# A change to a kernel

A Trainium2 kernel in Tile. Each change is traced through the code before it is run; then its result is given, and at the end why.

## The inputs

From the reference program:

~~~python
kernel_name = 'mk_prb_d4_jaxref_r8_3b6b15'
~~~

The reference program's inputs, by name, type and shape:

~~~text
L0_attn_x: float32 [4, 1024, 128]
L0_attn_Wk: float32 [128, 128]
L0_attn_Wv: float32 [128, 128]
L0_attn_Wq: float32 [128, 128]
L0_attn_Wout: float32 [128, 128]
L0_attn_W0: float32 [128, 128]
L0_attn_W1: float32 [128, 128]
L0_attn_Wg_decay: float32 [1, 128]
L0_attn_bg_decay: float32 [1]
L0_attn_Wg_lr: float32 [1, 128]
L0_attn_bg_lr: float32 [1]
L0_attn_Wg_mom: float32 [1, 128]
L0_attn_bg_mom: float32 [1]
L0_ffn_w12: float32 [8, 512, 128]
L0_ffn_w3: float32 [8, 128, 256]
L0_ffn_gate_w: float32 [8, 128]
L1_attn_Wq: float32 [128, 128]
L1_attn_bq: float32 [128]
L1_attn_Wk: float32 [128, 128]
L1_attn_bk: float32 [128]
L1_attn_Wv: float32 [128, 128]
L1_attn_bv: float32 [128]
L1_attn_Wo: float32 [128, 128]
L1_attn_bo: float32 [128]
L1_ffn_w_gate: int32 [384, 128]
L1_ffn_w_up: int32 [384, 128]
L1_ffn_w_down: int32 [128, 384]
L2_attn_ln_g: float32 [128]
L2_attn_ln_b: float32 [128]
L2_attn_mix_w: float32 [128, 1, 3]
L2_attn_mix_b: float32 [128]
L2_attn_Wi: float32 [128, 128]
L2_attn_bi: float32 [128]
L2_attn_Wsin: float32 [128, 32]
L2_attn_bsin: float32 [32]
L2_attn_Wd: float32 [128, 32]
L2_attn_bd: float32 [32]
L2_attn_Wsel: float32 [128, 32]
L2_attn_bsel: float32 [32]
L2_attn_Wso: float32 [32, 128]
L2_attn_bso: float32 [128]
L2_attn_Wg: float32 [128, 128]
L2_attn_bg: float32 [128]
L2_attn_Wout: float32 [128, 128]
L2_attn_bout: float32 [128]
L2_ffn_w_gate: int32 [384, 128]
L2_ffn_w_up: int32 [384, 128]
L2_ffn_w_down: int32 [128, 384]
L3_attn_pos_phases: float32 [2048, 128]
L3_attn_Wpv: float32 [128, 128]
L3_attn_bpv: float32 [128]
L3_attn_Wk: float32 [128, 128]
L3_attn_bk: float32 [128]
L3_attn_Wkv: float32 [128, 128]
L3_attn_bkv: float32 [128]
L3_attn_Wg1: float32 [256, 128]
L3_attn_bg1: float32 [128]
L3_attn_Wg2: float32 [128, 1]
L3_attn_bg2: float32 [1]
L3_attn_Wb1: float32 [128, 64]
L3_attn_bb1: float32 [64]
L3_attn_Wb2: float32 [64, 2]
L3_attn_bb2: float32 [2]
L3_attn_ln_g: float32 [128]
L3_attn_ln_b: float32 [128]
L3_attn_Wo: float32 [128, 128]
L3_attn_bo: float32 [128]
L3_ffn_w_gate: float32 [352, 128]
L3_ffn_w_up: float32 [352, 128]
L3_ffn_w_down: float32 [128, 352]
~~~

## The kernel

This version passes the check below.

~~~python
import math
from contextlib import ExitStack
import concourse.bass as bass
import concourse.tile as tile
from concourse import mybir
from concourse.masks import make_identity, make_upper_triangular
from concourse._compat import with_exitstack
F32 = mybir.dt.float32
I32 = mybir.dt.int32
AF = mybir.ActivationFunctionType
ALU = mybir.AluOpType
AX = mybir.AxisListType
P = 128
D = 128
B = 4
L = 1024
NT = L // P
NTT = B * NT
TB = 512
NBLK = B * L // TB
E = 8
HM = 256
HID = 384
NHC = HID // P
SD = 32
I3 = 352
W3P = 88
QB = 16
LN_EPS = 1e-5
GRAD_SCALE = 2.0 / 512.0
ERR_CLIP = 5.0
DEQ = 1.0 / 127.0
RSQRT_D = 1.0 / math.sqrt(D)
PI = math.pi
SIN_MAX = 3.1415925
ROUND_MAGIC = 12582912.0
C1 = 6.28125
C2 = 0.00193500518798828125
C3 = 2.0 * PI - C1 - C2
TWO_PI_HI = 6.2831854820251465
TWO_PI_LO = 2.0 * PI - TWO_PI_HI
W0_COLS = [("Wk", 128), ("WkT", 128), ("W0T", 128), ("WvT", 128), ("W1", 128), ("W1T", 128),
           ("Wq", 128), ("WoutT", 128), ("WgT", 3), ("gate_wT", E)]
W1_COLS = [("WqT", 128), ("WkvT", 256), ("WoT", 128), ("bq", 1)]
W2_COLS = [("Wi", 128), ("Wg", 128), ("Wout", 128), ("Wsin", SD), ("Wd", SD), ("Wsel", SD),
           ("Wso", 128), ("ln_g", 1), ("ln_b", 1), ("mix_w", 3), ("mix_b", 1), ("bi", 1),
           ("bg", 1), ("bso", 1), ("bsin", 1), ("bd", 1), ("bsel", 1)]
W3_COLS = [("Wpv", 128), ("Wkv", 128), ("Wk", 128), ("Wg1a", 128), ("Wg1b", 128), ("Wb1", 64),
           ("Wo", 128), ("Wg2", 1), ("Wb2", 2), ("bg1", 1), ("bb1", 1), ("ln_g", 1), ("ln_b", 1)]
ROW_COLS = [("bg0", 3), ("bkv1", 256), ("bo1", 128), ("bout2", 128), ("bpvkv3", 256),
            ("bk3", 128), ("bo3", 128), ("bg23", 1), ("bb23", 2)]
def _width(cols):
    return sum(n for _, n in cols)
def _cut(t, cols):
    out, at = {}, 0
    for name, n in cols:
        out[name] = t[:, at : at + n]
        at += n
    return out
@with_exitstack
def decoder4_kernel(
    ctx: ExitStack,
    tc: tile.TileContext,
    x_in: bass.AP,
    w0: bass.AP,
    w12T: bass.AP,
    w3T: bass.AP,
    w1: bass.AP,
    wgu1: bass.AP,
    wd1: bass.AP,
    w2: bass.AP,
    wgu2: bass.AP,
    wd2: bass.AP,
    w3: bass.AP,
    phases: bass.AP,
    wgate3: bass.AP,
    wup3: bass.AP,
    wdown3: bass.AP,
    rows: bass.AP,
    out: bass.AP,
):
    nc = tc.nc
    V, S, G, T = nc.vector, nc.scalar, nc.gpsimd, nc.tensor
    const = ctx.enter_context(tc.tile_pool(name="const", bufs=1))
    state = ctx.enter_context(tc.tile_pool(name="state", bufs=1))
    small = ctx.enter_context(tc.tile_pool(name="small", bufs=2))
    psum = ctx.enter_context(tc.tile_pool(name="psum", bufs=6, space=bass.MemoryType.PSUM))
    psacc = ctx.enter_context(tc.tile_pool(name="psacc", bufs=2, space=bass.MemoryType.PSUM))
    n_ps = [0]
    def ps(name="ps"):
        n_ps[0] += 1
        return psum.tile([P, 512], F32, tag="ps", name=f"{name}_{n_ps[0]}")
    x = []
    for b in range(B):
        xb = state.tile([P, NT, D], F32, tag=f"x{b}", name=f"x{b}")
        nc.sync.dma_start(out=xb, in_=x_in[b].rearrange("(j p) d -> p j d", p=P))
        x.append(xb)
    l0 = ExitStack()
    l0w = l0.enter_context(tc.tile_pool(name="l0w", bufs=1))
    l0p = l0.enter_context(tc.tile_pool(name="l0p", bufs=2))
    w0_sb = l0w.tile([P, _width(W0_COLS)], F32, tag="w0", name="w0_sb")
    G.dma_start(out=w0_sb, in_=w0)
    W0 = _cut(w0_sb, W0_COLS)
    rows_sb = const.tile([P, _width(ROW_COLS)], F32, tag="rows", name="rows_sb")
    G.dma_start(out=rows_sb, in_=rows.partition_broadcast(P))
    R = _cut(rows_sb, ROW_COLS)
    w12_sb = l0w.tile([P, E, 2 * HM], F32, tag="w12", name="w12_sb")
    nc.sync.dma_start(out=w12_sb.rearrange("p e h -> p (e h)"), in_=w12T)
    w3e_sb = l0w.tile([P, E, 2, D], F32, tag="w3e", name="w3e_sb")
    nc.sync.dma_start(out=w3e_sb.rearrange("p e c d -> p (e c d)"), in_=w3T)
    ident = const.tile([P, P], F32, tag="ident", name="ident")
    make_identity(nc, ident)
    ones = const.tile([P, P], F32, tag="ones", name="ones")
    G.memset(ones, 1.0)
    tri = const.tile([P, P], F32, tag="tri", name="tri")
    make_upper_triangular(nc, tri, val=1.0, diag=True)
    tri_s = const.tile([P, P], F32, tag="tri_s", name="tri_s")
    make_upper_triangular(nc, tri_s, val=1.0, diag=False)
    eps_c = const.tile([P, 1], F32, tag="eps", name="eps_c")
    G.memset(eps_c, LN_EPS)
    hpi_c = const.tile([P, 1], F32, tag="hpi", name="hpi_c")
    G.memset(hpi_c, PI / 2.0)
    w1_sb = const.tile([P, _width(W1_COLS)], F32, tag="w1", name="w1_sb")
    G.dma_start(out=w1_sb, in_=w1)
    W1 = _cut(w1_sb, W1_COLS)
    w2_sb = const.tile([P, _width(W2_COLS)], F32, tag="w2", name="w2_sb")
    G.dma_start(out=w2_sb, in_=w2)
    W2 = _cut(w2_sb, W2_COLS)
    w3_sb = const.tile([P, _width(W3_COLS)], F32, tag="w3", name="w3_sb")
    G.dma_start(out=w3_sb, in_=w3)
    W3 = _cut(w3_sb, W3_COLS)
    ffn_i, ffn_w = [], []
    for i, (gu, dn) in enumerate(((wgu1, wd1), (wgu2, wd2))):
        gui = l0w.tile([P, 2 * HID], I32, tag=f"gui{i}", name=f"gui{i}")
        nc.sync.dma_start(out=gui, in_=gu)
        dni = l0w.tile([P, NHC * D], I32, tag=f"dni{i}", name=f"dni{i}")
        nc.sync.dma_start(out=dni, in_=dn)
        ffn_i.append((gui, dni))
    xn = [state.tile([P, NT, D], F32, tag=f"xn{b}", name=f"xn{b}") for b in range(B)]
    xnT = [state.tile([P, L + 2], F32, tag=f"xnT{b}", name=f"xnT{b}") for b in range(B)]
    for b in range(B):
        G.memset(xnT[b][:, 0:1], 0.0)
        G.memset(xnT[b][:, L + 1 : L + 2], 0.0)
    def blk(t, i):
        c = 1 + (i % 2) * TB
        return t[i // 2][:, c : c + TB]
    def layernorm(src, dst):
        st = small.tile([P, NT, 6], F32, tag="ln_st", name="ln_st")
        mv = small.tile([P, NT, 2], F32, tag="ln_mv", name="ln_mv")
        for j in range(NT):
            V.bn_stats(st[:, j, :], src[:, j, :])
        for j in range(NT):
            V.bn_aggr(mv[:, j, :], st[:, j, :])
        rstd = small.tile([P, NT], F32, tag="ln_rstd", name="ln_rstd")
        S.activation(rstd, mv[:, :, 1], AF.Sqrt, bias=eps_c)
        V.reciprocal(rstd, rstd)
        for j in range(NT):
            V.tensor_scalar(
                dst[:, j, :], src[:, j, :], mv[:, j, 0:1], rstd[:, j : j + 1],
                ALU.subtract, ALU.mult,
            )
    def to_features(src, dst, g=None, bias=None):
        for h in range(2):
            pt = ps("pt")
            for j in range(4):
                T.transpose(pt[:, j * P : (j + 1) * P], src[:, 4 * h + j, :], ident)
            cols = dst[:, 1 + h * TB : 1 + (h + 1) * TB]
            if g is None:
                S.copy(cols, pt)
            else:
                S.activation(cols, pt, AF.Identity, bias=bias, scale=g)
    def mm(o, lhsT, rhs, start=True, stop=True):
        T.matmul(o, lhsT, rhs, start=start, stop=stop)
    def prologue():
        for b in range(B):
            layernorm(x[b], xn[b])
        for b in range(B):
            to_features(xn[b], xnT[b])
    def add_psum(i, p):
        h = (i % 2) * 4
        xv = x[i // 2][:, h : h + 4, :].rearrange("p j d -> p (j d)")
        V.tensor_tensor(xv, p, xv, ALU.add)
    def add_row(b, row, also=None):
        if also is not None:
            G.tensor_tensor(x[b], x[b], also, ALU.add)
        G.tensor_tensor(x[b], x[b], row.unsqueeze(1).to_broadcast([P, NT, D]), ALU.add)
    def ffn(guf, dnf, pool):
        for i in range(NBLK):
            xT = blk(xnT, i)
            hid = pool.tile([P, NHC, TB], F32, tag="ffn_hid", name="ffn_hid")
            for c in range(NHC):
                pg, pu = ps("pg"), ps("pu")
                mm(pg, guf[:, 0, c, :], xT)
                mm(pu, guf[:, 1, c, :], xT)
                sg = pool.tile([P, TB], F32, tag="ffn_sg", name="ffn_sg")
                S.activation(sg, pg, AF.Silu)
                V.tensor_tensor(hid[:, c, :], sg, pu, ALU.mult)
            po = ps("po")
            for j in range(4):
                for c in range(NHC):
                    mm(po[:, j * D : (j + 1) * D], hid[:, c, j * P : (j + 1) * P], dnf[:, c, :],
                       c == 0, c == NHC - 1)
            add_psum(i, po)
    def fp4(pool, dst, src, np_, n, tag):
        s3 = src.rearrange("p (n k) -> p n k", k=QB)
        d3 = dst.rearrange("p (n k) -> p n k", k=QB)
        def bc(t):
            return t[:np_, :].unsqueeze(2).to_broadcast([np_, n, QB])
        sc_ = pool.tile([P, n], F32, tag=f"{tag}_sc", name=f"{tag}_sc")
        V.tensor_reduce(sc_[:np_, :], s3, AX.X, ALU.max, apply_absolute_value=True)
        V.tensor_scalar(sc_[:np_, :], sc_[:np_, :], 1.0 / 6.0, 1e-12, ALU.mult, ALU.max)
        rs = pool.tile([P, n], F32, tag=f"{tag}_rs", name=f"{tag}_rs")
        V.reciprocal(rs[:np_, :], sc_[:np_, :])
        V.tensor_scalar(sc_[:np_, :], sc_[:np_, :], 0.5, None, ALU.mult)
        v_ = pool.tile([P, n * QB], F32, tag=f"{tag}_v", name=f"{tag}_v", bufs=1)
        v = v_[:np_, :]
        V.tensor_tensor(v.rearrange("p (n k) -> p n k", k=QB), s3, bc(rs), ALU.mult)
        S.activation(v, v, AF.Abs)
        sg_ = pool.tile([P, n * QB], F32, tag=f"{tag}_sg", name=f"{tag}_sg", bufs=1)
        sg = sg_[:np_, :]
        S.activation(sg, src, AF.Sign)
        c_ = pool.tile([P, n * QB], F32, tag=f"{tag}_c", name=f"{tag}_c", bufs=1)
        c = c_[:np_, :]
        V.tensor_scalar(c, v, 5.0, 2.0, ALU.is_gt, ALU.mult)
        V.scalar_tensor_tensor(c, v, 3.5, c, ALU.is_gt, ALU.add)
        V.scalar_tensor_tensor(c, v, 2.5, c, ALU.is_gt, ALU.add)
        V.tensor_scalar(c, c, 2.0, None, ALU.mult)
        for mid in (1.75, 1.25, 0.75, 0.25):
            V.scalar_tensor_tensor(c, v, mid, c, ALU.is_gt, ALU.add)
        V.tensor_tensor(c.rearrange("p (n k) -> p n k", k=QB),
                        c.rearrange("p (n k) -> p n k", k=QB), bc(sc_), ALU.mult)
        G.tensor_tensor(d3, c.rearrange("p (n k) -> p n k", k=QB),
                        sg.rearrange("p (n k) -> p n k", k=QB), ALU.mult)
    prologue()
    psc = ps("psc")
    for t in range(NTT):
        b, j = divmod(t, NT)
        mm(psc[:, t * E : (t + 1) * E], xnT[b][:, 1 + j * P : 1 + (j + 1) * P], W0["gate_wT"])
    NS = NTT * E
    def l0t(tag, n=NS):
        return l0w.tile([P, n], F32, tag=tag, name=tag)
    def by_e(t):
        return t.rearrange("p (t e) -> p t e", e=E)
    def over_e(t):
        return t.unsqueeze(2).to_broadcast([P, NTT, E])
    rank = l0w.tile([P, E], F32, tag="rank", name="rank")
    for e in range(E):
        G.memset(rank[:, e : e + 1], float(E - e))
    sc = l0t("sc")
    V.tensor_copy(sc, psc[:, :NS])
    best, hot = [], []
    for n in range(2):
        m = l0t(f"m{n}", NTT)
        V.tensor_reduce(m, by_e(sc), AX.X, ALU.max)
        w = l0t("w")
        V.tensor_tensor(by_e(w), by_e(sc), over_e(m), ALU.is_equal)
        V.tensor_tensor(by_e(w), by_e(w), rank.unsqueeze(1).to_broadcast([P, NTT, E]), ALU.mult)
        k = l0t("k", NTT)
        V.tensor_reduce(k, by_e(w), AX.X, ALU.max)
        oh = l0t(f"oh{n}")
        V.tensor_tensor(by_e(oh), by_e(w), over_e(k), ALU.is_equal)
        if n == 0:
            V.scalar_tensor_tensor(sc, oh, -3.0e38, sc, ALU.mult, ALU.add)
        best.append(m)
        hot.append(oh)
    e2 = l0t("e2", NTT)
    V.tensor_tensor(e2, best[1], best[0], ALU.subtract)
    S.activation(e2, e2, AF.Exp)
    p1 = l0t("p1", NTT)
    V.tensor_scalar(p1, e2, 1.0, None, ALU.add)
    V.reciprocal(p1, p1)
    p2 = l0t("p2", NTT)
    V.tensor_tensor(p2, e2, p1, ALU.mult)
    probs = l0t("probs")
    V.tensor_tensor(by_e(hot[0]), by_e(hot[0]), over_e(p1), ALU.mult)
    V.tensor_tensor(by_e(hot[1]), by_e(hot[1]), over_e(p2), ALU.mult)
    V.tensor_tensor(probs, hot[0], hot[1], ALU.add)
    tok_sum = l0w.tile([P, B], F32, tag="tok_sum", name="tok_sum")
    for b in range(B):
        V.tensor_reduce(tok_sum[:, b : b + 1], xnT[b][:, 1 : L + 1], AX.X, ALU.add)
    mean_c = l0w.tile([P, 1], F32, tag="mean_c", name="mean_c")
    V.tensor_reduce(mean_c, tok_sum, AX.X, ALU.add)
    mean_b = l0w.tile([P, P], F32, tag="mean_b", name="mean_b")
    V.tensor_scalar(mean_b, ones, mean_c, 1.0 / (B * L), ALU.mult, ALU.mult)
    pgt = ps("pgt")
    mm(pgt[:, 0:3], mean_b, W0["WgT"])
    gates = l0w.tile([P, 3], F32, tag="gates", name="gates")
    V.tensor_tensor(gates, pgt[:, 0:3], R["bg0"], ALU.add)
    S.activation(gates, gates, AF.Tanh, scale=0.5)
    V.tensor_scalar(gates, gates, 0.5, 0.5, ALU.mult, ALU.add)
    keep = l0w.tile([P, 1], F32, tag="keep", name="keep")
    V.tensor_scalar(keep, gates[:, 0:1], -1.0, 1.0, ALU.mult, ALU.add)
    nlr = l0w.tile([P, 1], F32, tag="nlr", name="nlr")
    V.tensor_scalar(nlr, gates[:, 1:2], -1.0, None, ALU.mult)
    mom0 = l0w.tile([P, 1], F32, tag="mom0", name="mom0")
    V.tensor_scalar(mom0, gates[:, 2:3], 0.0, None, ALU.mult)
    nWvT = l0w.tile([P, P], F32, tag="nWvT", name="nWvT")
    V.tensor_scalar(nWvT, W0["WvT"], -1.0, None, ALU.mult)
    pk = ps("pk")
    mm(pk[:, :P], W0["Wk"], W0["W0T"])
    WkW0 = l0w.tile([P, P], F32, tag="WkW0", name="WkW0")
    V.tensor_copy(WkW0, pk[:, :P])
    g1_ps = psacc.tile([P, 512], F32, tag="acc", name="g1_ps")
    g0_ps = psacc.tile([P, 512], F32, tag="acc", name="g0_ps")
    for i in range(NBLK):
        xT = blk(xnT, i)
        pp = ps("pp")
        mm(pp, WkW0, xT)
        s = l0p.tile([P, TB], F32, tag="s", name="s")
        S.activation(s, pp, AF.Tanh, scale=0.5)
        V.tensor_scalar(s, s, 0.5, 0.5, ALU.mult, ALU.add)
        a1 = l0p.tile([P, TB], F32, tag="a1", name="a1")
        V.tensor_tensor(a1, s, pp, ALU.mult)
        pe = ps("pe")
        mm(pe, nWvT, xT, True, False)
        mm(pe, W0["W1T"], a1, False, True)
        er = l0p.tile([P, TB], F32, tag="er", name="er")
        V.tensor_scalar(er, pe, ERR_CLIP, -ERR_CLIP, ALU.min, ALU.max)
        pd = ps("pd")
        mm(pd, W0["W1"], er)
        sp = l0p.tile([P, TB], F32, tag="sp", name="sp")
        V.scalar_tensor_tensor(sp, s, 1.0, a1, ALU.subtract, ALU.mult)
        G.tensor_tensor(sp, s, sp, ALU.subtract)
        d1 = l0p.tile([P, TB], F32, tag="d1", name="d1")
        V.tensor_tensor(d1, sp, pd, ALU.mult)
        tok = {}
        for nm, src in (("a1", a1), ("er", er), ("d1", d1)):
            pt = ps("ptk")
            for j in range(4):
                T.transpose(pt[:, j * P : (j + 1) * P], src[:, j * P : (j + 1) * P], ident)
            tt = l0p.tile([P, 4, P], F32, tag=f"{nm}_tok", name=f"{nm}_tok")
            S.copy(tt.rearrange("p j d -> p (j d)"), pt)
            tok[nm] = tt
        for j in range(4):
            first, last = i == 0 and j == 0, i == NBLK - 1 and j == 3
            mm(g1_ps[:, :P], tok["er"][:, j, :], tok["a1"][:, j, :], first, last)
            mm(g0_ps[:, :P], xn[i // 2][:, (i % 2) * 4 + j, :], tok["d1"][:, j, :], first, last)
    def stepped(w, g_ps, name):
        c = l0w.tile([P, P], F32, tag=f"{name}_c", name=f"{name}_c")
        V.tensor_scalar(c, g_ps, GRAD_SCALE, 1.0, ALU.mult, ALU.min)
        V.tensor_scalar(c, c, -1.0, None, ALU.max)
        V.tensor_scalar(c, c, nlr, mom0, ALU.mult, ALU.add)
        n = l0w.tile([P, P], F32, tag=name, name=name)
        V.scalar_tensor_tensor(n, w, keep, c, ALU.mult, ALU.add)
        return n
    W1n = stepped(W0["W1"], g1_ps[:, :P], "W1n")
    g0x = l0w.tile([P, P], F32, tag="g0x", name="g0x")
    V.tensor_copy(g0x, g0_ps[:, :P])
    pg0 = ps("pg0")
    mm(pg0[:, :P], W0["WkT"], g0x)
    W0nT = stepped(W0["W0T"], pg0[:, :P], "W0nT")
    pn = ps("pn")
    mm(pn[:, :P], W0["Wq"], W0nT)
    WqW0n = l0w.tile([P, P], F32, tag="WqW0n", name="WqW0n")
    V.tensor_copy(WqW0n, pn[:, :P])
    pm = ps("pm")
    mm(pm[:, :P], W1n, W0["WoutT"])
    W1nWo = l0w.tile([P, P], F32, tag="W1nWo", name="W1nWo")
    V.tensor_copy(W1nWo, pm[:, :P])
    for i, (gui, dni) in enumerate(ffn_i):
        guf = const.tile([P, 2, NHC, P], F32, tag=f"guf{i}", name=f"guf{i}")
        V.tensor_scalar(guf.rearrange("p a c h -> p (a c h)"), gui, DEQ, None, ALU.mult)
        dnf = const.tile([P, NHC, D], F32, tag=f"dnf{i}", name=f"dnf{i}")
        V.tensor_scalar(dnf.rearrange("p c d -> p (c d)"), dni, DEQ, None, ALU.mult)
        ffn_w.append((guf, dnf))
    chunks = [(0, 128), (128, 128), (256, 96)]
    PCS = const.tile([P, NT, 2, D], F32, tag="PCS", name="PCS")
    wq_T = const.tile([P, 2, I3], F32, tag="wq_T", name="wq_T")
    wd_T = const.tile([P, 3, D], F32, tag="wd_T", name="wd_T")
    with tc.tile_pool(name="prep", bufs=1) as prep:
        ph = prep.tile([P, NT, D], F32, tag="ph", name="ph")
        nc.sync.dma_start(out=ph, in_=phases.rearrange("(j p) d -> p j d", p=P))
        kr = prep.tile([P, NT, D], F32, tag="kr", name="kr")
        for consts in ((C1, C2, C3), (TWO_PI_HI, TWO_PI_LO)):
            V.tensor_scalar(kr, ph, 1.0 / (2.0 * PI), ROUND_MAGIC, ALU.mult, ALU.add)
            V.tensor_scalar(kr, kr, -ROUND_MAGIC, None, ALU.add)
            for cst in consts:
                V.scalar_tensor_tensor(ph, kr, -cst, ph, ALU.mult, ALU.add)
        V.tensor_scalar(ph, ph, SIN_MAX, -SIN_MAX, ALU.min, ALU.max)
        S.activation(PCS[:, :, 1, :], ph, AF.Sin)
        S.activation(ph, ph, AF.Abs)
        S.activation(PCS[:, :, 0, :], ph, AF.Sin, bias=hpi_c, scale=-1.0)
        for a, src in enumerate((wgate3, wup3)):
            wn = prep.tile([W3P, 4, D], F32, tag="wn", name="wn")
            nc.sync.dma_start(out=wn, in_=src.rearrange("(c p) d -> p c d", p=W3P))
            wn2 = wn.rearrange("p c d -> p (c d)")
            fp4(prep, wn2, wn2, W3P, 4 * D // QB, "qw")
            pt = ps("ptw")
            for c in range(4):
                T.transpose(pt[:, c * W3P : (c + 1) * W3P], wn[:, c, :], ident[:W3P, :W3P])
            S.copy(wq_T[:, a, :], pt[:, :I3])
        wdn = prep.tile([P, I3], F32, tag="wdn", name="wdn")
        nc.sync.dma_start(out=wdn, in_=wdown3)
        fp4(prep, wdn, wdn, P, I3 // QB, "qd")
        pt = ps("ptd")
        for c, (o, n) in enumerate(chunks):
            T.transpose(pt[:n, c * P : c * P + P], wdn[:, o : o + n], ident)
        for c, (o, n) in enumerate(chunks):
            S.copy(wd_T[:n, c, :], pt[:n, c * P : c * P + P])
    for i in range(NBLK):
        xT = blk(xnT, i)
        for e in range(E):
            hid = l0p.tile([P, 2, TB], F32, tag="moe_hid", name="moe_hid")
            for c in range(2):
                ph1, ph2 = ps("ph1"), ps("ph2")
                mm(ph1, w12_sb[:, e, c * P : (c + 1) * P], xT)
                mm(ph2, w12_sb[:, e, HM + c * P : HM + (c + 1) * P], xT)
                sg = l0p.tile([P, TB], F32, tag="moe_sg", name="moe_sg")
                S.activation(sg, ph1, AF.Silu)
                V.tensor_tensor(hid[:, c, :], sg, ph2, ALU.mult)
            po = ps("pmoe")
            for j in range(4):
                for c in range(2):
                    mm(po[:, j * D : (j + 1) * D], hid[:, c, j * P : (j + 1) * P],
                       w3e_sb[:, e, c, :], c == 0, c == 1)
            for j in range(4):
                t = 4 * i + j
                xv = x[i // 2][:, (i % 2) * 4 + j, :]
                V.scalar_tensor_tensor(
                    xv, po[:, j * D : (j + 1) * D], probs[:, t * E + e : t * E + e + 1], xv,
                    ALU.mult, ALU.add,
                )
        pq = ps("pq")
        mm(pq, WqW0n, xT)
        hq = l0p.tile([P, TB], F32, tag="hq", name="hq")
        S.activation(hq, pq, AF.Silu)
        pr = ps("pr")
        for j in range(4):
            mm(pr[:, j * D : (j + 1) * D], hq[:, j * P : (j + 1) * P], W1nWo)
        add_psum(i, pr)
    l0.close()
    l12 = ExitStack()
    big = l12.enter_context(tc.tile_pool(name="big", bufs=4))
    with tc.tile_pool(name="l1p", bufs=2) as l1p:
        prologue()
        for b in range(B):
            add_row(b, R["bo1"])
        for b in range(B):
            QT = big.tile([P, L + 2], F32, tag="b2", name="QT")
            for h in range(2):
                pq = ps("pq1")
                mm(pq, W1["WqT"], blk(xnT, 2 * b + h))
                z = l1p.tile([P, TB], F32, tag="qz", name="qz")
                S.activation(z, pq, AF.Identity, bias=W1["bq"])
                t = l1p.tile([P, TB], F32, tag="qt", name="qt")
                V.tensor_scalar(t, z, 0.0, None, ALU.min)
                S.activation(t, t, AF.Exp)
                V.scalar_tensor_tensor(QT[:, h * TB : (h + 1) * TB], z, 0.0, t, ALU.max, ALU.add)
            kv_ps = psacc.tile([P, 512], F32, tag="acc", name="kv_ps")
            ks_ps = psacc.tile([P, 512], F32, tag="acc", name="ks_ps")
            for jj in range(NT // 2):
                pkv = ps("pkv")
                for u in range(2):
                    j = 2 * jj + u
                    mm(pkv[:, u * 256 : (u + 1) * 256], xnT[b][:, 1 + j * P : 1 + (j + 1) * P],
                       W1["WkvT"])
                kv = l1p.tile([P, 2, 256], F32, tag="kv", name="kv")
                V.tensor_tensor(
                    kv, pkv.rearrange("p (u c) -> p u c", u=2),
                    R["bkv1"].unsqueeze(1).to_broadcast([P, 2, 256]), ALU.add,
                )
                kt = l1p.tile([P, 2, D], F32, tag="kt", name="kt")
                V.tensor_scalar(kt, kv[:, :, 0:D], 0.0, None, ALU.min)
                S.activation(kt, kt, AF.Exp)
                kk = l1p.tile([P, 2, D], F32, tag="kk", name="kk")
                V.scalar_tensor_tensor(kk, kv[:, :, 0:D], 0.0, kt, ALU.max, ALU.add)
                for u in range(2):
                    first, last = jj == 0 and u == 0, jj == NT // 2 - 1 and u == 1
                    mm(kv_ps[:, :D], kv[:, u, D:256], kk[:, u, :], first, last)
                    mm(ks_ps[:, 0:1], kk[:, u, :], ones[:, 0:1], first, last)
            kvT = l1p.tile([P, D], F32, tag="kvT", name="kvT")
            V.tensor_copy(kvT, kv_ps[:, :D])
            po = ps("pkvo")
            mm(po[:, :D], kvT, W1["WoT"])
            aug = l1p.tile([P, D + 1], F32, tag="aug", name="aug")
            V.tensor_copy(aug[:, :D], po[:, :D])
            V.tensor_scalar(aug[:, D : D + 1], ks_ps[:, 0:1], 1e-6, None, ALU.add)
            for j in range(NT):
                pc = ps("pc")
                mm(pc[:, : D + 1], QT[:, j * P : (j + 1) * P], aug)
                rz = l1p.tile([P, 1], F32, tag="rz", name="rz")
                V.reciprocal(rz, pc[:, D : D + 1])
                V.scalar_tensor_tensor(
                    x[b][:, j, :], pc[:, :D], rz, x[b][:, j, :], ALU.mult, ALU.add
                )
        ffn(*ffn_w[0], l1p)
    with tc.tile_pool(name="l2p", bufs=2) as l2p, tc.tile_pool(name="l2s", bufs=1) as l2s:
        prologue()
        hT, mixT = [], []
        for b in range(B):
            hn = l2p.tile([P, NT, D], F32, tag="hn", name="hn")
            layernorm(xn[b], hn)
            add_row(b, R["bout2"], xn[b])
            h = big.tile([P, L + 2], F32, tag="b1", name="hT")
            G.memset(h[:, 0:1], 0.0)
            G.memset(h[:, L + 1 : L + 2], 0.0)
            to_features(hn, h, g=W2["ln_g"], bias=W2["ln_b"])
            mx = big.tile([P, L + 2], F32, tag="b2", name="mixT")
            mv = mx[:, 1 : L + 1]
            V.tensor_scalar(mv, h[:, 1 : L + 1], W2["mix_w"][:, 1:2], W2["mix_b"],
                            ALU.mult, ALU.add)
            V.scalar_tensor_tensor(mv, h[:, 0:L], W2["mix_w"][:, 0:1], mv, ALU.mult, ALU.add)
            V.scalar_tensor_tensor(mv, h[:, 2 : L + 2], W2["mix_w"][:, 2:3], mv,
                                   ALU.mult, ALU.add)
            hT.append(h)
            mixT.append(mx)
        par = {}
        for nm, w, bias, fn in (("xs", "Wsin", "bsin", AF.Tanh), ("dec", "Wd", "bd", AF.Sigmoid),
                                ("sel", "Wsel", "bsel", AF.Sigmoid)):
            t = l2s.tile([P, L], F32, tag=nm, name=nm)
            for h in range(2):
                pst = ps("pst")
                for b in range(B):
                    mm(pst[b * SD : (b + 1) * SD, :], W2[w], blk(mixT, 2 * b + h))
                S.activation(t[:, h * TB : (h + 1) * TB], pst, fn, bias=W2[bias])
            par[nm] = t
        drive = l2s.tile([P, L], F32, tag="drive", name="drive")
        V.scalar_tensor_tensor(drive, par["dec"], 1.0, par["xs"], ALU.subtract, ALU.mult)
        states = l2s.tile([P, L], F32, tag="states", name="states")
        V.tensor_tensor_scan(states, par["dec"], drive, 0.0, ALU.mult, ALU.subtract)
        V.tensor_tensor(states, par["sel"], states, ALU.mult)
        for i in range(NBLK):
            b, h = divmod(i, 2)
            mT = blk(mixT, i)
            pu, pgg, py = ps("pu2"), ps("pgg"), ps("py")
            mm(pu, W2["Wi"], mT)
            u = l2p.tile([P, TB], F32, tag="u", name="u")
            S.activation(u, pu, AF.Tanh, bias=W2["bi"])
            mm(pgg, W2["Wg"], mT)
            g = l2p.tile([P, TB], F32, tag="g", name="g")
            S.activation(g, pgg, AF.Sigmoid, bias=W2["bg"])
            rb = slice(b * SD, (b + 1) * SD)
            mm(py, W2["Wso"][rb, :], states[rb, h * TB : (h + 1) * TB])
            y = l2p.tile([P, TB], F32, tag="y", name="y")
            V.scalar_tensor_tensor(y, py, W2["bso"], u, ALU.add, ALU.subtract)
            V.tensor_tensor(y, y, g, ALU.mult)
            V.tensor_tensor(y, y, u, ALU.add)
            po = ps("po2")
            for j in range(4):
                mm(po[:, j * D : (j + 1) * D], y[:, j * P : (j + 1) * P], W2["Wout"])
            add_psum(i, po)
        ffn(*ffn_w[1], l2p)
    l12.close()
    with tc.tile_pool(name="l3s", bufs=1) as l3s:
        prologue()
        for b in range(B):
            add_row(b, R["bo3"], xn[b])
        plg = psacc.tile([P, 512], F32, tag="acc", name="plg")
        with tc.tile_pool(name="l3g", bufs=2) as l3g:
            for b in range(B):
                ghT = l3g.tile([P, L + 2], F32, tag="ghT", name="ghT")
                G.memset(ghT[:, L + 1 : L + 2], 0.0)
                bhT = l3g.tile([P, L + 2], F32, tag="bhT", name="bhT")
                for h in range(2):
                    c = 1 + h * TB
                    pgh, pbh = ps("pgh"), ps("pbh")
                    mm(pgh, W3["Wg1a"], xnT[b][:, c : c + TB], True, False)
                    mm(pgh, W3["Wg1b"], xnT[b][:, c - 1 : c - 1 + TB], False, True)
                    S.activation(ghT[:, c : c + TB], pgh, AF.Gelu, bias=W3["bg1"])
                    mm(pbh[:64, :], W3["Wb1"], xnT[b][:, c : c + TB])
                    S.activation(bhT[:64, c : c + TB], pbh[:64, :], AF.Gelu, bias=W3["bb1"][:64, :])
                for j in range(NT):
                    o = (b * NT + j) * 4
                    c = 1 + j * P
                    mm(plg[:, o : o + 1], ghT[:, c : c + P], W3["Wg2"])
                    mm(plg[:, o + 1 : o + 2], ghT[:, c + 1 : c + 1 + P], W3["Wg2"])
                    mm(plg[:, o + 2 : o + 4], bhT[:64, c : c + P], W3["Wb2"][:64, :])
        lg = l3s.tile([P, NTT, 4], F32, tag="lg", name="lg")
        V.tensor_copy(lg.rearrange("p t c -> p (t c)"), plg[:, : NTT * 4])
        gate = l3s.tile([P, NTT, 2], F32, tag="gate", name="gate")
        S.activation(gate, lg[:, :, 0:2], AF.Sigmoid, bias=R["bg23"])
        bl = l3s.tile([P, NTT, 2], F32, tag="bl", name="bl")
        V.tensor_tensor(bl, lg[:, :, 2:4], R["bb23"].unsqueeze(1).to_broadcast([P, NTT, 2]),
                        ALU.add)
        bm = l3s.tile([P, NTT], F32, tag="bm", name="bm")
        V.tensor_reduce(bm, bl, AX.X, ALU.max)
        V.tensor_tensor(bl, bl, bm.unsqueeze(2).to_broadcast([P, NTT, 2]), ALU.subtract)
        S.activation(bl, bl, AF.Exp)
        V.tensor_reduce(bm, bl, AX.X, ALU.add)
        V.reciprocal(bm, bm)
        V.tensor_tensor(bl, bl, bm.unsqueeze(2).to_broadcast([P, NTT, 2]), ALU.mult)
        g1c = l3s.tile([P, NTT], F32, tag="g1c", name="g1c")
        V.tensor_copy(g1c, gate[:, :, 0])
        gx = l3s.tile([P, B, NT + 1], F32, tag="gx", name="gx")
        G.memset(gx[:, :, 0:1], 0.0)
        for b in range(B):
            V.tensor_tensor_scan(gx[:, b, 1 : NT + 1], ones[:, :NT],
                                 g1c[:, b * NT : (b + 1) * NT], 0.0, ALU.mult, ALU.add)
        gxc = l3s.tile([P, B, NT], F32, tag="gxc", name="gxc")
        V.tensor_copy(gxc, gx[:, :, 0:NT])
        pgc = ps("pgc")
        mm(pgc[:, :NTT], tri, g1c, True, False)
        mm(pgc[:, :NTT], ones, gxc.rearrange("p b j -> p (b j)"), False, True)
        gcs = l3s.tile([P, NTT], F32, tag="gcs", name="gcs")
        V.tensor_scalar(gcs, pgc[:, :NTT], 1.0, None, ALU.max)
        S.activation(gcs, gcs, AF.Sqrt)
        V.reciprocal(gcs, gcs)
        wpos = l3s.tile([P, NTT], F32, tag="wpos", name="wpos")
        V.tensor_scalar(wpos, bl[:, :, 0], RSQRT_D, None, ALU.mult)
        wkv = l3s.tile([P, NTT], F32, tag="wkv", name="wkv")
        V.scalar_tensor_tensor(wkv, bl[:, :, 1], RSQRT_D, gcs, ALU.mult, ALU.mult)
        with (
            tc.tile_pool(name="l3p", bufs=2) as l3p,
            tc.tile_pool(name="l3f", bufs=2) as l3f,
        ):
            for b in range(B):
                KSC = l3p.tile([P, NT, 2, D], F32, tag="KSC", name="KSC")
                for h in range(2):
                    pk = ps("pk3")
                    for j in range(4):
                        c = 1 + (4 * h + j) * P
                        mm(pk[:, j * D : (j + 1) * D], xnT[b][:, c : c + P], W3["Wk"])
                    th = l3p.tile([P, 4, D], F32, tag="th", name="th")
                    V.tensor_tensor(th, pk.rearrange("p (j d) -> p j d", j=4),
                                    R["bk3"].unsqueeze(1).to_broadcast([P, 4, D]), ALU.add)
                    S.activation(th, th, AF.Tanh)
                    kh = KSC[:, 4 * h : 4 * h + 4, :, :]
                    S.activation(kh[:, :, 1, :], th, AF.Sin, scale=PI)
                    S.activation(th, th, AF.Abs)
                    S.activation(kh[:, :, 0, :], th, AF.Sin, bias=hpi_c, scale=-PI)
                bld = l3p.tile([P, NT, D], F32, tag="bld", name="bld")
                run = None
                for j in range(NT):
                    t = b * NT + j
                    c = 1 + j * P
                    pv = ps("pv3")
                    mm(pv[:, 0:D], xnT[b][:, c : c + P], W3["Wpv"])
                    mm(pv[:, D : 2 * D], xnT[b][:, c + 1 : c + 1 + P], W3["Wkv"])
                    pvk = l3p.tile([P, 2, D], F32, tag="pvk", name="pvk")
                    V.tensor_tensor(pvk.rearrange("p a d -> p (a d)"), pv[:, : 2 * D], R["bpvkv3"],
                                    ALU.add)
                    val = l3p.tile([P, 4, D], F32, tag="val", name="val", bufs=3)
                    V.tensor_tensor(val[:, 0:2, :], PCS[:, j, :, :],
                                    pvk[:, 0:1, :].to_broadcast([P, 2, D]), ALU.mult)
                    V.scalar_tensor_tensor(val[:, 2:4, :], KSC[:, j, :, :], gate[:, t, 1:2],
                                           pvk[:, 1:2, :].to_broadcast([P, 2, D]),
                                           ALU.mult, ALU.mult)
                    pm = ps("pm3")
                    for half, m in ((0, tri), (1, tri_s)):
                        o = pm[:, half * 256 : (half + 1) * 256]
                        r = slice(2 * half, 2 * half + 2)
                        mm(o, m, val[:, r, :], True, run is None)
                        if run is not None:
                            mm(o, ones, run[:, r, :], False, True)
                    if j < NT - 1:
                        if run is None:
                            run = val
                        else:
                            nxt = l3p.tile([P, 4, D], F32, tag="run", name="run")
                            G.tensor_tensor(nxt, run, val, ALU.add)
                            run = nxt
                    pm4 = pm.rearrange("p (a d) -> p a d", a=4)
                    ret = l3p.tile([P, 2, 2, D], F32, tag="ret", name="ret")
                    V.tensor_tensor(ret[:, 0, :, :], pm4[:, 0:2, :], PCS[:, j, :, :], ALU.mult)
                    V.tensor_tensor(ret[:, 1, :, :], pm4[:, 2:4, :], KSC[:, j, :, :], ALU.mult)
                    rsum = l3p.tile([P, 2, D], F32, tag="rsum", name="rsum")
                    G.tensor_tensor(rsum, ret[:, :, 0, :], ret[:, :, 1, :], ALU.add)
                    V.tensor_scalar(bld[:, j, :], rsum[:, 1, :], wkv[:, t : t + 1], None, ALU.mult)
                    V.scalar_tensor_tensor(bld[:, j, :], rsum[:, 0, :], wpos[:, t : t + 1],
                                           bld[:, j, :], ALU.mult, ALU.add)
                layernorm(bld, bld)
                lnT = l3p.tile([P, L + 2], F32, tag="lnT", name="lnT", bufs=1)
                to_features(bld, lnT, g=W3["ln_g"], bias=W3["ln_b"])
                for h in range(2):
                    po = ps("po3")
                    for j in range(4):
                        c = 1 + (4 * h + j) * P
                        mm(po[:, j * D : (j + 1) * D], lnT[:, c : c + P], W3["Wo"])
                    add_psum(2 * b + h, po)
                for h in range(2):
                    i = 2 * b + h
                    xq = l3f.tile([P, 4, D], F32, tag="xq", name="xq")
                    fp4(l3f, xq.rearrange("p j d -> p (j d)"),
                        xn[b][:, 4 * h : 4 * h + 4, :].rearrange("p j d -> p (j d)"),
                        P, 4 * D // QB, "qx")
                    pt = ps("ptx")
                    for j in range(4):
                        T.transpose(pt[:, j * P : (j + 1) * P], xq[:, j, :], ident)
                    xqT = l3f.tile([P, TB], F32, tag="xqT", name="xqT")
                    S.copy(xqT, pt)
                    hh = l3f.tile([P, 4, I3], F32, tag="hh", name="hh")
                    for j in range(4):
                        pg, pu = ps("pg3"), ps("pu3")
                        mm(pg[:, :I3], xqT[:, j * P : (j + 1) * P], wq_T[:, 0, :])
                        mm(pu[:, :I3], xqT[:, j * P : (j + 1) * P], wq_T[:, 1, :])
                        sg = l3f.tile([P, I3], F32, tag="sg3", name="sg3")
                        S.activation(sg, pg[:, :I3], AF.Silu)
                        V.tensor_tensor(hh[:, j, :], sg, pu[:, :I3], ALU.mult)
                    hf = hh.rearrange("p j f -> p (j f)")
                    fp4(l3f, hf, hf, P, 4 * I3 // QB, "qh")
                    hqT = l3f.tile([P, 3, TB], F32, tag="hqT", name="hqT", bufs=1)
                    for c, (o, n) in enumerate(chunks):
                        pt = ps("pth")
                        for j in range(4):
                            T.transpose(pt[:n, j * P : (j + 1) * P], hh[:, j, o : o + n], ident)
                        S.copy(hqT[:n, c, :], pt[:n, :])
                    po = ps("pof")
                    for j in range(4):
                        for c, (o, n) in enumerate(chunks):
                            mm(po[:, j * D : (j + 1) * D], hqT[:n, c, j * P : (j + 1) * P],
                               wd_T[:n, c, :], c == 0, c == 2)
                    add_psum(i, po)
                    nc.sync.dma_start(
                        out=out[b, h * TB : (h + 1) * TB, :].rearrange("(j p) d -> p j d", p=P),
                        in_=x[b][:, 4 * h : 4 * h + 4, :],
                    )
def _layouts(a):
    import numpy as np
    a = {k: np.asarray(v) for k, v in a.items()}
    def pack(cols, parts):
        full = []
        for name, n in cols:
            p = parts[name]
            p = p.reshape(p.shape[0], -1)
            if p.shape[0] < P:
                p = np.concatenate([p, np.zeros((P - p.shape[0], p.shape[1]), p.dtype)])
            assert p.shape == (P, n), (name, p.shape)
            full.append(p)
        return np.ascontiguousarray(np.concatenate(full, axis=1))
    p0 = lambda n: a["L0_attn_" + n]
    p1 = lambda n: a["L1_attn_" + n]
    p2 = lambda n: a["L2_attn_" + n]
    p3 = lambda n: a["L3_attn_" + n]
    four = lambda v: np.concatenate([v] * B, axis=0)
    out = {"x_in": a["L0_attn_x"]}
    out["w0"] = pack(W0_COLS, {
        "Wk": p0("Wk"), "WkT": p0("Wk").T, "W0T": p0("W0").T, "WvT": p0("Wv").T,
        "W1": p0("W1"), "W1T": p0("W1").T, "Wq": p0("Wq"), "WoutT": p0("Wout").T,
        "WgT": np.concatenate([p0("Wg_decay"), p0("Wg_lr"), p0("Wg_mom")]).T,
        "gate_wT": a["L0_ffn_gate_w"].T,
    })
    out["w12T"] = a["L0_ffn_w12"].transpose(2, 0, 1).reshape(P, -1)
    out["w3T"] = (
        a["L0_ffn_w3"].reshape(E, D, 2, P).transpose(3, 0, 2, 1).reshape(P, -1)
    )
    out["w1"] = pack(W1_COLS, {
        "WqT": p1("Wq").T, "WkvT": np.concatenate([p1("Wk"), p1("Wv")]).T,
        "WoT": p1("Wo").T, "bq": p1("bq"),
    })
    for i in (1, 2):
        f = lambda n: a[f"L{i}_ffn_" + n]
        out[f"wgu{i}"] = np.concatenate([f("w_gate"), f("w_up")]).T
        out[f"wd{i}"] = f("w_down").reshape(D, NHC, P).transpose(2, 1, 0).reshape(P, -1)
    out["w2"] = pack(W2_COLS, {
        "Wi": p2("Wi"), "Wg": p2("Wg"), "Wout": p2("Wout"), "Wsin": p2("Wsin"), "Wd": p2("Wd"),
        "Wsel": p2("Wsel"), "Wso": four(p2("Wso")), "ln_g": p2("ln_g"), "ln_b": p2("ln_b"),
        "mix_w": p2("mix_w"), "mix_b": p2("mix_b"), "bi": p2("bi"), "bg": p2("bg"),
        "bso": p2("bso"), "bsin": four(p2("bsin")), "bd": four(p2("bd")),
        "bsel": four(p2("bsel")),
    })
    out["w3"] = pack(W3_COLS, {
        "Wpv": p3("Wpv"), "Wkv": p3("Wkv"), "Wk": p3("Wk"), "Wg1a": p3("Wg1")[:D],
        "Wg1b": p3("Wg1")[D:], "Wb1": p3("Wb1"), "Wo": p3("Wo"), "Wg2": p3("Wg2"),
        "Wb2": p3("Wb2"), "bg1": p3("bg1"), "bb1": p3("bb1"), "ln_g": p3("ln_g"),
        "ln_b": p3("ln_b"),
    })
    out["phases"] = p3("pos_phases")[:L]
    out["wgate3"] = a["L3_ffn_w_gate"]
    out["wup3"] = a["L3_ffn_w_up"]
    out["wdown3"] = a["L3_ffn_w_down"]
    out["rows"] = np.concatenate([
        p0("bg_decay"), p0("bg_lr"), p0("bg_mom"), p1("bk"), p1("bv"), p1("bo"), p2("bout"),
        p3("bpv"), p3("bkv"), p3("bk"), p3("bo"), p3("bg2"), p3("bb2"),
    ])
    return {k: np.ascontiguousarray(v) for k, v in out.items()}
_INS = ["x_in", "w0", "w12T", "w3T", "w1", "wgu1", "wd1", "w2", "wgu2", "wd2", "w3", "phases",
        "wgate3", "wup3", "wdown3", "rows"]
def kernel(**inputs):
    import concourse.bacc as _bacc
    import concourse.tile as _tile
    from concourse import mybir as _mybir
    from concourse.bass_utils import run_bass_kernel_spmd as _run
    laid = _layouts(inputs)
    nc = _bacc.Bacc("TRN2", target_bir_lowering=False, num_devices=1)
    arrays, args = {}, []
    for name in _INS:
        v = laid[name]
        arrays[f"in_{name}_dram"] = v
        args.append(nc.dram_tensor(f"in_{name}_dram", v.shape, _mybir.dt.from_np(v.dtype),
                                   kind="ExternalInput").ap())
    args.append(nc.dram_tensor("out_0_dram", (B, L, D), F32, kind="ExternalOutput").ap())
    with _tile.TileContext(nc) as tc:
        decoder4_kernel(tc, *args)
    r = _run(nc, [arrays], core_ids=[0])
    return r.results[0]["out_0_dram"]
~~~

## The check

Each version is built for the chip and then run in the instruction-level simulator with its race detector on. The run must end, and the outputs must be finite and agree with the reference within bounds. A version can fail by a data race, a semaphore race, a deadlock, NaN or inf, wrong values, a read of memory that it has not written, or a refusal by the build. The simulator fills memory that was never written with NaN and refuses most reads of bytes that still belong to an earlier tile. Tile gives a tile its slot at its first write; tiles of one tag take their slots in the order in which the code first writes them, while other ready work may be reordered; a deadlock over slots is found when the kernel is built. The race detector takes semaphore waits and drains, with what follows from them, as order. Queue order serves between TensorE's matmuls and transposes, except in the row-tile case below; on another engine it does not order a compute instruction's write after an earlier compute instruction's read, whatever the distance. It also counts as data races, when nothing orders them, two engines on one PSUM bank and 32-partition quadrant, reads included; two matmuls from different row tiles of one tiling mode into one bank and quadrant; and two Pool instructions in which different Q7 cores both read or both write the same 16 partitions, the cores being counted from each operand's start partition. A wait on an engine's compute instruction covers its earlier compute instructions. Most reads of SBUF or PSUM bytes last written under another tensor's name are refused, padding included.

## Change 1, to the kernel above

~~~diff
--- before.py
+++ after.py
@@ -26,6 +26,10 @@
 I3 = 352
 W3P = 88
 QB = 16
+NS8 = NTT * E
+NX = 71
+NXG = (NX + 3) // 4
+RND = 8388608.0
 LN_EPS = 1e-5
 GRAD_SCALE = 2.0 / 512.0
 ERR_CLIP = 5.0
@@ -86,6 +90,9 @@
     small = ctx.enter_context(tc.tile_pool(name="small", bufs=2))
     psum = ctx.enter_context(tc.tile_pool(name="psum", bufs=6, space=bass.MemoryType.PSUM))
     psacc = ctx.enter_context(tc.tile_pool(name="psacc", bufs=2, space=bass.MemoryType.PSUM))
+    dram = ctx.enter_context(tc.tile_pool(name="dram", bufs=1, space=bass.MemoryType.DRAM))
+    xs_d = dram.tile([NXG * 4 * P, D], F32, tag="xs_d", name="xs_d")
+    ys_d = dram.tile([NXG * 4 * P, D], F32, tag="ys_d", name="ys_d")
     n_ps = [0]
     def ps(name="ps"):
         n_ps[0] += 1
@@ -271,10 +278,58 @@
     V.reciprocal(p1, p1)
     p2 = l0t("p2", NTT)
     V.tensor_tensor(p2, e2, p1, ALU.mult)
-    probs = l0t("probs")
-    V.tensor_tensor(by_e(hot[0]), by_e(hot[0]), over_e(p1), ALU.mult)
-    V.tensor_tensor(by_e(hot[1]), by_e(hot[1]), over_e(p2), ALU.mult)
-    V.tensor_tensor(probs, hot[0], hot[1], ALU.add)
+    ohs = l0t("ohs")
+    V.tensor_tensor(ohs, hot[0], hot[1], ALU.add)
+    pct = ps("pct")
+    mm(pct[:, 0:NS], tri_s, ohs)
+    mm(pct[:, NS : 2 * NS], ones, ohs)
+    tot = l0t("sc")
+    tot3 = tot.rearrange("p (e t) -> p e t", t=NTT)
+    V.tensor_copy(tot3, pct[:, NS : 2 * NS].rearrange("p (t e) -> p e t", e=E))
+    cont = l0t("cont")
+    G.memset(cont, 1.0)
+    G.memset(cont.rearrange("p (e t) -> p e t", t=NTT)[:, :, 0:1], 0.0)
+    incl = l0t("incl")
+    V.tensor_tensor_scan(incl, cont, tot, 0.0, ALU.mult, ALU.add)
+    incl3 = incl.rearrange("p (e t) -> p e t", t=NTT)
+    n_e = l0t("n_e", E)
+    V.tensor_scalar(n_e, incl3[:, :, NTT - 1], 1.0 / P, 63.5 / P, ALU.mult, ALU.add)
+    V.tensor_scalar(n_e, n_e, RND, -RND, ALU.add, ALU.add)
+    end_e = l0t("end_e", E)
+    V.tensor_tensor_scan(end_e, ones[:, :E], n_e, 0.0, ALU.mult, ALU.add)
+    sta_e = l0t("sta_e", E)
+    V.tensor_tensor(sta_e, end_e, n_e, ALU.subtract)
+    V.tensor_tensor(incl, incl, tot, ALU.subtract)
+    pos = l0t("pos")
+    V.scalar_tensor_tensor(pos.rearrange("p (e t) -> p e t", t=NTT),
+                           sta_e.unsqueeze(2).to_broadcast([P, E, NTT]), float(P), incl3,
+                           ALU.mult, ALU.add)
+    posr = l0t("w")
+    V.tensor_tensor(by_e(posr), pct[:, 0:NS].rearrange("p (t e) -> p t e", e=E),
+                    pos.rearrange("p (e t) -> p t e", t=NTT), ALU.add)
+    slots = []
+    for n in range(2):
+        V.tensor_tensor(hot[n], hot[n], posr, ALU.mult)
+        sl = l0t(f"slf{n}", NTT)
+        V.tensor_reduce(sl, by_e(hot[n]), AX.X, ALU.add)
+        si = const.tile([P, NTT], mybir.dt.uint32, tag=f"slot{n}", name=f"slot{n}")
+        V.tensor_copy(si, sl)
+        slots.append(si)
+    tid = l0w.tile([1, NX + 1, E], F32, tag="tid", name="tid")
+    G.iota(tid, pattern=[[1, NX + 1], [0, E]], base=0, channel_multiplier=0,
+           allow_small_or_imprecise_dtypes=True)
+    V.tensor_tensor(tid, end_e[0:1, :].unsqueeze(1).to_broadcast([1, NX + 1, E]), tid, ALU.is_le)
+    te_f = l0w.tile([1, NX + 1], F32, tag="te_f", name="te_f")
+    V.tensor_reduce(te_f, tid, AX.X, ALU.add)
+    te_i = l0w.tile([1, NX + 1], I32, tag="te_i", name="te_i")
+    V.tensor_scalar(te_i, te_f, float(E - 1), None, ALU.min)
+    for t in range(NTT):
+        b, j = divmod(t, NT)
+        for n in range(2):
+            G.indirect_dma_start(
+                out=xs_d, out_offset=bass.IndirectOffsetOnAxis(ap=slots[n][:, t : t + 1], axis=0),
+                in_=xn[b][:, j, :], in_offset=None,
+            )
     tok_sum = l0w.tile([P, B], F32, tag="tok_sum", name="tok_sum")
     for b in range(B):
         V.tensor_reduce(tok_sum[:, b : b + 1], xnT[b][:, 1 : L + 1], AX.X, ALU.add)
@@ -397,29 +452,58 @@
             T.transpose(pt[:n, c * P : c * P + P], wdn[:, o : o + n], ident)
         for c, (o, n) in enumerate(chunks):
             S.copy(wd_T[:n, c, :], pt[:n, c * P : c * P + P])
+    for g in range(NXG):
+        nt = min(4, NX - 4 * g)
+        rows_g = slice(4 * g * P, (4 * g + nt) * P)
+        xs = l0p.tile([P, 4, D], F32, tag="a1_tok", name="xs")
+        nc.sync.dma_start(out=xs[:, :nt, :],
+                          in_=xs_d[rows_g, :].rearrange("(u p) d -> p u d", p=P))
+        pt = ps("pxs")
+        for u in range(nt):
+            T.transpose(pt[:, u * P : (u + 1) * P], xs[:, u, :], ident)
+        xsT = l0p.tile([P, 4 * P], F32, tag="s", name="xsT")
+        S.copy(xsT[:, : nt * P], pt[:, : nt * P])
+        hT = l0p.tile([P, 4, 2, P], F32, tag="moe_hT", name="moe_hT")
+        exs = []
+        for u in range(nt):
+            lds, (ex,) = nc.values_load_multi_w_load_instructions(
+                te_i[0:1, 4 * g + u : 4 * g + u + 1], engines=[T.engine], min_val=0, max_val=E - 1,
+                skip_runtime_bounds_check_because="a count of experts, cut to the last one's index",
+            )
+            for ld in lds:
+                tc.keep_in_program_order(ld)
+            exs.append(ex)
+            ph = ps("ph")
+            mm(ph, xsT[:, u * P : (u + 1) * P], w12_sb[:, bass.ds(ex, 1), :])
+            sg = l0p.tile([P, HM], F32, tag="sp", name="moe_sg")
+            S.activation(sg, ph[:, :HM], AF.Silu)
+            hid = l0p.tile([P, HM], F32, tag="d1", name="moe_hid")
+            V.tensor_tensor(hid, sg, ph[:, HM:], ALU.mult)
+            ph2 = ps("ph2")
+            for c in range(2):
+                T.transpose(ph2[:, c * P : (c + 1) * P], hid[:, c * P : (c + 1) * P], ident)
+            V.tensor_copy(hT[:, u, :, :].rearrange("p c s -> p (c s)"), ph2[:, : 2 * P])
+        po = ps("pmoe")
+        for u in range(nt):
+            for c in range(2):
+                mm(po[:, u * D : (u + 1) * D], hT[:, u, c, :],
+                   w3e_sb[:, bass.ds(exs[u], 1), c, :], c == 0, c == 1)
+        ys = l0p.tile([P, 4, D], F32, tag="er_tok", name="ys")
+        S.copy(ys[:, :nt, :].rearrange("p u d -> p (u d)"), po[:, : nt * D])
+        nc.sync.dma_start(out=ys_d[rows_g, :].rearrange("(u p) d -> p u d", p=P),
+                          in_=ys[:, :nt, :])
     for i in range(NBLK):
         xT = blk(xnT, i)
-        for e in range(E):
-            hid = l0p.tile([P, 2, TB], F32, tag="moe_hid", name="moe_hid")
-            for c in range(2):
-                ph1, ph2 = ps("ph1"), ps("ph2")
-                mm(ph1, w12_sb[:, e, c * P : (c + 1) * P], xT)
-                mm(ph2, w12_sb[:, e, HM + c * P : HM + (c + 1) * P], xT)
-                sg = l0p.tile([P, TB], F32, tag="moe_sg", name="moe_sg")
-                S.activation(sg, ph1, AF.Silu)
-                V.tensor_tensor(hid[:, c, :], sg, ph2, ALU.mult)
-            po = ps("pmoe")
-            for j in range(4):
-                for c in range(2):
-                    mm(po[:, j * D : (j + 1) * D], hid[:, c, j * P : (j + 1) * P],
-                       w3e_sb[:, e, c, :], c == 0, c == 1)
-            for j in range(4):
-                t = 4 * i + j
-                xv = x[i // 2][:, (i % 2) * 4 + j, :]
-                V.scalar_tensor_tensor(
-                    xv, po[:, j * D : (j + 1) * D], probs[:, t * E + e : t * E + e + 1], xv,
-                    ALU.mult, ALU.add,
+        for j in range(4):
+            t = 4 * i + j
+            xv = x[i // 2][:, (i % 2) * 4 + j, :]
+            for n, pr_ in ((0, p1), (1, p2)):
+                yg = l0p.tile([P, D], F32, tag="yg", name="yg", bufs=6)
+                G.indirect_dma_start(
+                    out=yg, out_offset=None, in_=ys_d,
+                    in_offset=bass.IndirectOffsetOnAxis(ap=slots[n][:, t : t + 1], axis=0),
                 )
+                V.scalar_tensor_tensor(xv, yg, pr_[:, t : t + 1], xv, ALU.mult, ALU.add)
         pq = ps("pq")
         mm(pq, WqW0n, xT)
         hq = l0p.tile([P, TB], F32, tag="hq", name="hq")
~~~

### Trace

1. The diff, in order.
 - Constants: `NX = 71`, `NXG = 18`, `RND = 2^23`.
 - A DRAM pool with `xs_d` and `ys_d`, each [9216, 128] F32.
 - Routing: `probs` goes. `ohs`, bank `pct`, `tot` (tag sc), `cont`, `incl`, `n_e`, `end_e`, `sta_e`, `pos`, `posr` (tag w), `slot0/1`, `tid`, `te_f` and `te_i` come in.
 - 64 scatters from `xn` into `xs_d`.
 - The dense expert loop becomes 18 groups over `xs_d`, with PE registers indexing `w12_sb` and `w3e_sb`. It uses tags a1_tok, s, sp, d1, er_tok and the new moe_hT.
 - 64 gathers from `ys_d` into `yg` (6 buffers), added into `x`.

2. Ranks. `mm(pct[:, 0:NS], tri_s, ohs)` sums k < m, an exclusive rank within a tile of tokens. The `ones` product fills columns 256 to 511 with totals. Both fit one 2 KiB bank. The second start clears bits, not data, as the Trainium skill's PSUM page states, and neither group adds again. `NS` is 256 and is defined above the loop. This closes.

3. Counts. `tot` is laid out expert by tile, and `cont` is 0 at each expert's t = 0, so `incl` restarts there. `n_e = round((c + 63.5)/128)`: c = 0 gives 0.496, so 0; c = 1 gives 0.504, so 1; c = 128 gives 1.496, so 1; c = 129 gives 1.504, so 2. This is a ceiling. `n_e` reads `incl` before the subtraction makes it exclusive. `pos` is 128 * start + earlier tiles' count, and `posr` adds the local rank. Each chosen (token, expert) pair therefore gets a distinct row. No two rows repeat inside one scatter, which the Trainium skill's DMA page requires.

4. Bounds. There are 4096 * 2 = 8192 pairs. Ceilings over eight experts give at most 64 + 7 = 71 tiles, so the highest row is below 9088, under 9216. `te` counts the experts whose end is <= the tile number and is cut to 7. Trip 0 gives the first non-empty expert; an unused trip 70 gives 7. `ex` stays in 0..7.

5. Could reused tags deadlock? `sc`'s last reader is the second top-k pass, before `tot` is written. `w` is read by `k` and `oh` before `posr`. In the group loop, a1_tok and s are consumed by the transposes and matmuls of the same group. `sg` and `hid` end with `ph2`. `exs` holds four values, used by `po` in that group. The PSUM ring of six sees `pt`, `ph`, `ph2`, `po` in order, each evacuated by S or V. No cycle appears.

6. Space, in bytes at 32-byte padding.
 - State: 16384 + 16384 + 16512 = 49280; small: 576.
 - Const: rows 4128, four squares 2048, two columns 64, w1 2080, w2 2496, w3 3360, slots 256, FFN 9216, PCS 8192, wq_T 2816, wd_T 1536; total 36192.
 - l0w: weights 37952; old routing 4896 with `probs` gone; new routing 4096 + 96 + 256 + 2304 + 576; gates and matrices 5312; total 55488.
 - l0p: five tags of 4096, three token tags of 4096, moe_hT 8192, hq 4096, yg 3072; total 48128.
 - prep: 4096 + 4096 + 2048 + 256 + 6144 + 1408 + 192 + 4224 = 22464.
 The sum is 212128, against about 212,800, so about 700 bytes are spare. It fits.

7. Operands. Pool instructions touch SBUF and DRAM only. The indirect DMAs are issued from Pool, which the skill's DMA page gives for indirect transfers. `w12_sb[:, bass.ds(ex, 1), :]` is 512 columns, one bank. `ph[:, :HM]` is the gate half and `ph[:, HM:]` the up half, as before. The VectorE product has one PSUM input. The `po` groups run u then c, so no partial sum is open when the next start clears the bank. Nothing illegal shows.

8. Ordering. Scatter, load, store and gather all name the tiles `xs_d` and `ys_d`, so the tile history joins a group's load to all 64 scatters and each gather to the `ys_d` stores. `yg` is rewritten only after its VectorE reader. `xn` is not rewritten until the next prologue. No unordered pair was found.

9. Who writes each row of `xs_d` before it is loaded? The only writers are the 64 scatters of 128 rows: exactly 8192 distinct rows. The reader is `nc.sync.dma_start(out=xs[:, :nt, :], in_=xs_d[rows_g, :]...)`. Groups 0 to 16 read 512 rows each and group 17 has nt = 3, so rows 0 to 9087 are read, 9088 in all. Whatever the routing, 9088 - 8192 = 896 rows are read without a writer. With c_e = 1000, for example, that expert takes eight tiles (1024 rows) and rows 1000 to 1023 of its block are never written; the tiles past the last expert's end are empty throughout. No memset or DMA fills `xs_d` first.

10. Could those rows be harmless? In `mm(ph, xsT..., w12)` an empty slot is an output partition, so NaN would stay in its own row there. `hid` is then transposed; a data-moving transpose keeps that row in its own column, and `ys_d` rows of empty slots are never gathered, since the gathers use `slots`. The final output could therefore stay finite. The read itself still happens. The check names a read of unwritten memory as a failure in its own right.

11. `ys_d`: groups write rows 0 to 9087 and gathers read rows below that. Every gathered row has a writer, so this closes.

12. Forecast. Routing, space, slots and ordering hold. The certain fault on every schedule is the group load from `xs_d`, which covers 896 rows that no scatter wrote. It is met at the load, before the NaN reaches any arithmetic, so the unwritten read ranks first and NaN on the way second. The remaining doubt is whether the simulator applies that rule to a DRAM tile when the dead rows are never gathered.

Verdict before the run: it reads memory that it has not written, or goes out of bounds (chance of passing: 22 in 100).

### Result

The version produced NaN or inf.

~~~text
NonfiniteError: xs_d_72 has 11520 nan elements, 17.578125%
~~~

## Trying a fix

Step 9. 11520 NaN at 17.578125% means 65536 elements: one full `xs_d` group load, 512 rows of 128, with 90 unwritten rows. `xs_d` needs finite contents before the scatters. Likewise, `ys_d`'s whole-tile gather source contains rows 9088 to 9215, which no group stores.

~~~diff
--- before.py
+++ after.py
@@ -93,5 +93,5 @@
     dram = ctx.enter_context(tc.tile_pool(name="dram", bufs=1, space=bass.MemoryType.DRAM))
     xs_d = dram.tile([NXG * 4 * P, D], F32, tag="xs_d", name="xs_d")
-    ys_d = dram.tile([NXG * 4 * P, D], F32, tag="ys_d", name="ys_d")
+    ys_d = dram.tile([NX * P, D], F32, tag="ys_d", name="ys_d")
     n_ps = [0]
     def ps(name="ps"):
@@ -324,4 +324,7 @@
     te_i = l0w.tile([1, NX + 1], I32, tag="te_i", name="te_i")
     V.tensor_scalar(te_i, te_f, float(E - 1), None, ALU.min)
+    for k in range(NXG * 4 * P // L):
+        nc.sync.dma_start(out=xs_d[k * L : (k + 1) * L, :].rearrange("(j p) d -> p j d", p=P),
+                          in_=xn[k % B])
     for t in range(NTT):
         b, j = divmod(t, NT)
~~~

Nine DMAs of 1024 rows cover all 9216 rows of `xs_d` with finite `xn` values, and the tile history orders each before the scatters. Padding results are never gathered. `ys_d` now has 9088 rows, exactly those the 18 groups store. No SBUF or PSUM is added. The remaining risk lies in what the NaN stop hid: ordering of the indirect DMAs, the register-indexed matmuls, or routing values. Chance of passing: 77 in 100.

The patched version passed the check.

The run confirms that with `xs_d` filled before the scatters, the loads, routing and expert products pass; the patched version was not run on a chip. It cures the fault: the padding rows now hold finite `xn` values. The smaller `ys_d` was not tested alone, so its need is not proven. The scatters now wait for the nine fills.

## Why change 1 failed

The rule that decides the case is the check's own: DRAM that was never written holds NaN, and a load counts even where its result is thrown away. Before the change each expert ran over all of `xnT`, so no padded buffer existed.

Chip harm of the failing version is unclear. The gathers read only slotted rows, and the matmul on `xsT` keeps slots apart. However, stale DRAM bytes could be NaN or Inf, and the Trainium skill's TensorE page describes a transpose as a MATMUL in transpose mode against an identity. Whether such values would stay in their own row there is not shown.

The trace in hindsight. The trace reached the true cause, but the forecast named another kind of failure: the run reported NaN, not a refused read. Step 9 decided the cause. Step 12 is false where it ranks the "unwritten read" first and "NaN on the way second": the printed error is a `NonfiniteError` on `xs_d` itself. Step 10's "a data-moving transpose keeps that row in its own column" rests on a guess. The result settles step 12's doubt: the check does inspect a DRAM tile whose dead rows are never gathered. Step 6's 212128 bytes recount, and the patched version adds none to them.

To carry over. When dense work becomes a scatter into a padded buffer, compare rows scattered with rows loaded, and find a writer for every padding row. If the simulator's NaN fill supplies them, a DRAM load may be reported as NaN even though no gather uses those rows.
